# A change to a kernel

A Trainium2 kernel in raw Bass. Each change is traced through the code before it is run; then its result is given, and at the end why.

## The inputs

From the reference program:

~~~python
kernel_name = 'mk_gnn_ffn_d1_gnn_r8_eb9bb8'
~~~

The reference program's inputs, by name, type and shape:

~~~text
x: float32 [6250, 256]
src: int32 [100000]
dst: int32 [100000]
edge_weight: float32 [100000]
L0_gnn_Wq1: float32 [256, 256]
L0_gnn_bq1: float32 [256]
L0_gnn_Wk1: float32 [256, 256]
L0_gnn_bk1: float32 [256]
L0_gnn_Wv1: float32 [256, 256]
L0_gnn_bv1: float32 [256]
L0_gnn_We1: float32 [1, 256]
L0_gnn_Wskip1: float32 [256, 256]
L0_gnn_bskip1: float32 [256]
L0_gnn_Wbeta1: float32 [768, 1]
L0_gnn_Wq2: float32 [256, 256]
L0_gnn_bq2: float32 [256]
L0_gnn_Wk2: float32 [256, 256]
L0_gnn_bk2: float32 [256]
L0_gnn_Wv2: float32 [256, 256]
L0_gnn_bv2: float32 [256]
L0_gnn_We2: float32 [1, 256]
L0_gnn_Wskip2: float32 [256, 256]
L0_gnn_bskip2: float32 [256]
L0_gnn_Wbeta2: float32 [768, 1]
L0_ffn_gate_w: float32 [256, 8]
L0_ffn_gate_b: float32 [8]
L0_ffn_w1: float32 [8, 256, 1024]
L0_ffn_b1: float32 [8, 1024]
L0_ffn_w2: float32 [8, 1024, 256]
L0_ffn_b2: float32 [8, 256]
~~~

## The kernel

This version passes the check below. Parts that the changes do not touch are left out, as marked.

~~~python
from contextlib import ExitStack
import numpy as np
import concourse.bass as bass
from concourse import mybir
F32 = mybir.dt.float32
I32 = mybir.dt.int32
ALU = mybir.AluOpType
ACT = mybir.ActivationFunctionType
AX = mybir.AxisListType.X
ds = bass.ds
P = 128
NODES, EDGES, D, HEADS = 6250, 100000, 256, 8
HD = D // HEADS
LAYERS = 3
J = 4
SE = P * J
SUPER = -(-EDGES // SE)
# ... lines 18 to 27 stand in the diff
QX = 2 * D + HEADS
BIG = 1e30
HUGE = 1e38
SCALE = float(HD) ** -0.5
FAR = 1 << 20
START = 1
EXPERTS, FF = 8, 1024
CAP = max(1, -(-5 * NODES // (4 * EXPERTS)))
# ... lines 36 to 42 stand in the diff
    def at(self, iteration):
        assert self.n in (0, self.per), (self.n, self.per)
        self.base, self.n = iteration * self.per + self.start, 0
    def inc(self, ins):
        self.n += 1
        ins.then_inc(self.sem, 1)
    def wait(self):
        self.eng.wait_ge(self.sem, self.base + self.n)
    def link(self, ins):
        self.inc(ins)
        self.wait()
KB = 13
KACT = 4
SEMAPHORES = ""
def build(nc, a, out):
    dram = lambda name, shape, dt=F32: nc.dram_tensor(name, shape, dt, kind="Internal").ap()
# ... lines 59 to 66 stand in the diff
    y_dram = dram("y_dram", (EXPERTS * 2 * HALF, D))
    with ExitStack() as ctx:
        def sb(name, shape, dt=F32):
            return ctx.enter_context(nc.sbuf_tensor("s_" + name, shape, dt))
# ... lines 71 to 74 left out
        psQ = pb("psQ", [P, 4, 512])
        psG = pb("psG", [P, 512])
# ... lines 77 to 83 stand in the diff
        iota_c = sb("iota_c", [P, 1])
        ident = sb("ident", [P, P])
        tri = sb("tri", [P, P])
        ones = sb("ones", [P, P])
        selA = sb("selA", [PB, HEADS])
# ... lines 89 to 119 stand in the diff
        lhs2 = sb("lhs2", [HEADS, U, HEADS])
        ccol = sb("ccol", [PB, 1])
        gd = sb("gd", [PB, 1])
# ... lines 123 to 134 stand in the diff
        rden = sb("rden", [P, 2, HEADS])
# ... lines 136 to 140 left out
        mv = sb("mv", [P, 2, 2])
# ... lines 142 to 148 stand in the diff
            n = int(np.prod(shape))
            assert at + n <= room, (at, n)
            names = " ".join(f"d{i}" for i in range(len(shape)))
            flat = of[:, at:at + n]
            if dt is not None:
                flat = flat.bitcast(dt)
            if len(shape) == 1:
                return flat, at + n
            return flat.rearrange(f"p ({names}) -> p {names}",
                                  **{f"d{i}": x for i, x in enumerate(shape)}), at + n
# ... lines 159 to 164 left out
        dloc, o = view(o, 2, SE)
        res2, o = view(o, 2, SE + 1)
# ... lines 167 to 187 stand in the diff
        qxb, o = view(o, 2, QX)
# ... lines 189 to 202 left out
        kv_in = [[sem(f"kv_in_{r}_{i}") for i in range(U)] for r in range(2)]
        q_in = [sem(f"q_in_{i}") for i in range(U)]
# ... lines 205 to 208 left out
        pst = [sem(f"proj_stored_{i}") for i in range(2)]
# ... lines 210 to 234 stand in the diff
        NGATE = NBLK * EXPERTS
# ... lines 236 to 243 left out
        run, o = view(o, NBLK, EXPERTS, of=accT, room=ACCN)
# ... lines 245 to 248 left out
        base, o = view(o, NBLK, of=accT, room=ACCN)
# ... lines 250 to 263 left out
        xsc, _ = view(o, EU, D)
        yb, _ = view(o1, CT, D)
# ... lines 266 to 537 left out
        def _(sp):
            sp.dma_start(lastI[0:KH, :], a["last"].to_broadcast([KH, SUPER - 1])).then_inc(s["last_in"], 16)
            sp.wait_ge(s["steps_ready"], 1)
            for g in range(2):
                for h in range(HEADS):
                    sp.dma_start(res_dram[g * KH * HEADS + h:(g + 1) * KH * HEADS:HEADS, :],
                                 res2[0:KH, g, :]).then_inc(s["setup_st"], 16)
                for i in range(3):
                    sp.dma_start(meta_dram[i:i + 1, g * KH:(g + 1) * KH].rearrange("a k -> k a"),
# ... lines 547 to 553 stand in the diff
            sp.wait_ge(s["setup_st"], 2 * (HEADS + 3) * 16 + 16)
# ... lines 555 to 563 left out
            with sp.Fori(0, LAYERS) as l:
# ... lines 565 to 569 left out
                sp.dma_start(we_bc[:, :], a["we"][ds(l, 1), :].to_broadcast([P, D])).then_inc(s["w_in"], 16)
# ... lines 571 to 573 left out
                with sp.Fori(0, PAIRS) as m:
                    for r in range(2):
                        sp.wait_ge(s["tr_done"], l * NBLK + m * 2 + r + 1)
                        sp.dma_start(hb[:, r, :], h_dram[ds((m * 2 + r) * P, P), :]).then_inc(hb_in[r], 16)
# ... lines 578 to 595 stand in the diff
                with sp.Fori(0, LOOPS) as m:
                    for r in range(EU):
                        sp.wait_ge(s["hout_ready"], l * PAIRS + m * EU + r + 1)
                        sp.dma_start(xr[:, r, :, :], qx_dram[ds((m * EU + r) * 2 * P, 2 * P), 0:D]
                                     .rearrange("(n p) d -> p n d", n=2)).then_inc(xr_in[r], 16)
# ... lines 601 to 611 stand in the diff
            pool.iota(part_i[:, 1:3], [[KH, 2]], base=0, channel_multiplier=1).then_inc(s["iotas"], 1)
            pool.iota(sel_i[0:PB, 0:HEADS], [[-1, HEADS]], base=0, channel_multiplier=1).then_inc(s["iotas"], 1)
            pool.iota(sel_i[0:PB, HEADS:HEADS + U], [[-HEADS, U]], base=0, channel_multiplier=1
                      ).then_inc(s["iotas"], 1)
            pool.iota(sel_i[0:HEADS, HEADS + U:], [[0, U], [1, HEADS]], base=0, channel_multiplier=-1
                      ).then_inc(s["iotas"], 1)
            pool.memset(ones[:, :], 1.0).then_inc(s["iotas"], 1)
            pool.memset(Us[:, :], 0.0).then_inc(s["iotas"], 1)
            pool.memset(G[:, :, :, :, :].rearrange("p r i j n -> p (r i j n)"), 0.0).then_inc(s["zeros"], 1)
            pool.wait_ge(s["zeros"], 1)
            ZW = 2 * U * J * P
            flat_slots = slots_dram.rearrange("(p r) d -> p (r d)", p=P)
            for i in range(ZERO_DMAS):
                pool.dma_start(flat_slots[:, i * ZW:(i + 1) * ZW], G[:, :, :, :, :].rearrange(
                    "p r i j n -> p (r i j n)")).then_inc(s["zero_st"], 16)
            pool.wait_ge(s["t_ready"], 1)
            for g in range(2):
                for name, dst in (("dst", rawI), ("src", srcR), ("ew", ewF)):
                    pool.indirect_dma_start(dst[0:KH, g, :], None, a[name],
                                            bass.IndirectOffsetOnAxis(ap=tI[0:KH, g:g + 1], axis=0)
# ... lines 632 to 637 left out
            with pool.Fori(0, LAYERS) as l:
# ... lines 639 to 643 left out
                pool.memset(accT[:, :], 0.0).then_inc(s["acc_zero"], 1)
                with pool.Fori(0, PAIRS) as m:
                    for r in range(2):
                        pool.wait_ge(s["pout"], l * NBLK + m * 2 + r + 1)
                        pool.dma_start(kv_dram[ds((m * 2 + r) * P, P), :], kvb[:, r, :]).then_inc(pst[r], 16)
                        pool.dma_start(qx_dram[ds((m * 2 + r) * P, P), :], qxb[:, r, :]).then_inc(pst[r], 16)
# ... lines 650 to 670 stand in the diff
                        pool.wait_ge(s["hout_ready"], l * PAIRS + m * EU + r + 1 + EU)
# ... lines 672 to 675 left out
        def _(act):
# ... lines 677 to 681 left out
            act.wait_ge(s["zero_st"], ZERO_DMAS * 16)
            with act.Fori(0, LAYERS) as l:
                with act.Fori(0, PAIRS) as m:
                    for r in range(2):
                        gi = l * NBLK + m * 2 + r
                        act.wait_ge(s["tr_done"], gi + 1 + 2)
# ... lines 688 to 734 stand in the diff
                        act.wait_ge(s["z_ready"], l * PAIRS + m * EU + r + 1)
                        act.activation(ez[:, :], zc[:, :], ACT.Exp, scale=-1.0).then_inc(s["z_exp"], 1)
            moe_act(act)
        @block.tensor
        def _(pe):
            pe.wait_ge(s["steps_ready"], 1)
            for g in range(2):
                for i, arr in enumerate((srcF, dloc, ewF)):
                    bank = (psQ[:, 0, :], psQ[:, 1, :], psQ[:, 2, :], psQ[:, 3, :], psG[:, :], psA[:, :])[3 * g + i]
                    for j in range(J):
                        last = pe.transpose(bank[:, j * P:j * P + KH], arr[0:KH, g, j:SE:J], ident[0:KH, 0:KH])
                    last.then_inc(s["setup_t"], 1)
            pe.wait_ge(s["setup_done"], 1)
            with pe.Fori(0, LAYERS) as l:
                pe.wait_ge(s["w_in"], (l + 1) * (7 * 16))
                held(pe)
                with pe.Fori(0, PAIRS) as m:
                    for r in range(2):
# ... lines 753 to 755 left out
                        for c in range(2):
                            last = pe.transpose(psG[:, c * P:(c + 1) * P], hb[:, r, c * P:(c + 1) * P], ident[:, :])
                        last.then_inc(s["tr_done"], 1)
                        pe.wait_ge(s["hT_done"], gi + 1 + START)
                        pe.wait_ge(s["ev_done"], gi + 1)
                        for half in range(2):
                            for c in range(2):
                                last = pe.matmul(psQ[:, 2 * r + half, :], hT[:, r, c, :],
# ... lines 764 to 833 stand in the diff
        def _(dve):
            setup = Chain(dve, s["setup_chain"])
# ... lines 836 to 887 left out
            r_first, r_last, r_blk, cont, whole, t0, t1, t2, t3, crs = [x[0:HEADS, :] for x in row]
# ... lines 889 to 896 stand in the diff
            dve.tensor_scalar(dn8[:, :], cont, 1.0, BIG, ALU.subtract, ALU.mult)
            dve.tensor_scalar(dd8[:, :], whole, 1.0, BIG, ALU.subtract, ALU.mult)
# ... lines 899 to 930 left out
            with dve.Fori(0, LAYERS) as l:
# ... lines 932 to 936 left out
                def project(m, first):
                    for r in range(2):
# ... lines 939 to 944 left out
                        dve.tensor_tensor(qxb[:, r, 0:2 * D], psQ[:, 2 * r + 1, :], bias_bc[:, 2 * D:],
                                          ALU.add).then_inc(s["ev_done"], 1)
                        dve.wait_ge(s["ev_done"], gi + 1 + 2)
                        pc.link(dve.tensor_tensor(qprod, qxb[:, r, D:2 * D], we_bc[:, :], ALU.mult))
                        dve.tensor_reduce(qxb[:, r, 2 * D:QX], qprod.rearrange("p (h d) -> p h d", h=HEADS),
                                          AX, ALU.add).then_inc(s["pout"], 1)
# ... lines 951 to 971 stand in the diff
                    cb.at(bn.g)
                    dve.wait_ge(s["res_in"], (bn.g + 1) * 16)
                    dve.wait_ge(s["at_done"], bn.g + 1)
                    cb.link(dve.tensor_tensor_scan(F1[:, :], res[:, 0:SE], psT[0:PB, :], -BIG, ALU.add, ALU.max))
# ... lines 976 to 984 stand in the diff
                def maxima_3(bn):
                    dve.wait_ge(s["max_down"], bn.g + 1)
                    cb.link(dve.tensor_copy(ccol[:, :], psB[0:PB, 32:33]))
                    cb.link(dve.tensor_tensor_scan(F2[:, :], res[:, 0:SE], psT[0:PB, :], ccol[:, 0:1],
                                                   ALU.add, ALU.max))
                    cb.inc(dve.tensor_tensor_scan(M[:, ::-1], res[:, SE:0:-1], F2[:, ::-1], -BIG,
                                                  ALU.add, ALU.max))
                    cb.wait()
                    dve.sem_inc(s["scanned"], 1)
                    cb.inc(dve.tensor_tensor(Dm[:, :], psT[0:PB, :], M[:, :], ALU.subtract))
                    cb.inc(dve.tensor_tensor(gd[:, :], ccol[:, :], M[:, 0:1], ALU.subtract))
                def maxima_4(bn):
                    cb.inc(dve.tensor_scalar(crossOH[:, :], iota_r[0:PB, :], crossc[:, ds(bn.B, 1)], None,
                                             ALU.is_equal))
# ... lines 999 to 1048 stand in the diff
                ep = Chain(dve, s["ep_chain"], 12)
                with dve.Fori(0, LOOPS) as m:
                    for r in range(EU):
                        it = l * PAIRS + m * EU + r
# ... lines 1053 to 1059 stand in the diff
                        ep.inc(dve.tensor_tensor(tew[:, :, :], two[:, :, :, HD + 1], rden[:, :, :], ALU.mult))
                        ep.link(dve.tensor_tensor(split(ov), two[:, :, :, 0:HD], bc(rden[:, :, :]), ALU.mult))
# ... lines 1062 to 1114 left out
~~~

## The check

Each version is built for the chip and then run in the instruction-level simulator with its race detector on. The run must end, and the outputs must be finite and agree with the reference within bounds. A version can fail by a data race, a semaphore race, a deadlock, NaN or inf, wrong values, a read of memory that it has not written, or a refusal by the build. The simulator fills memory that was never written with NaN and refuses most reads of bytes that still belong to an earlier tile. The race detector takes semaphore waits and drains, with what follows from them, as order. Queue order serves between TensorE's matmuls and transposes, except in the row-tile case below; on another engine it does not order a compute instruction's write after an earlier compute instruction's read, whatever the distance. It also counts as data races, when nothing orders them, two engines on one PSUM bank and 32-partition quadrant, reads included; two matmuls from different row tiles of one tiling mode into one bank and quadrant; and two Pool instructions in which different Q7 cores both read or both write the same 16 partitions, the cores being counted from each operand's start partition. A wait on an engine's compute instruction covers its earlier compute instructions. Most reads of SBUF or PSUM bytes last written under another tensor's name are refused, padding included.

## Change 1, to the kernel above

~~~diff
--- before.py
+++ after.py
@@ -18,10 +18,13 @@
 NBLK = 50
 REAL_BLK = -(-NODES // P)
 NPAD = NBLK * P
-U = 4
+U = 5
 STEPS = -(-(SUPER + REAL_BLK - 1) // U) * U
 NB = STEPS // U
-KH = STEPS // 2
+RS = 2 * U
+LAG = 7
+KH = -(-STEPS // 2)
+SLOTS = 2 * KH
 PB = U * HEADS
 AW = HD + 2
 QW = D + HEADS
@@ -36,7 +39,7 @@
 CAPP = 1024
 CT = CAPP // P
 HALF = 489
-assert NB % 2 == 1 and NBLK % 10 == 0 and 2 * HALF >= CAP and STEPS % 2 == 0
+assert NB % 2 == 1 and NBLK % 10 == 0 and 2 * HALF >= CAP
 class Chain:
     def __init__(self, eng, sem, per=None, start=0):
         self.eng, self.sem, self.per, self.start, self.base, self.n = eng, sem, per, start, start, 0
@@ -59,8 +62,8 @@
     h_dram = dram("h_dram", (NPAD, D))
     kv_dram = dram("kv_dram", (NPAD, 2 * D))
     qx_dram = dram("qx_dram", (NPAD, QX))
-    res_dram = dram("res_dram", (STEPS * HEADS, SE + 1))
-    meta_dram = dram("meta_dram", (4, STEPS))
+    res_dram = dram("res_dram", (SLOTS * HEADS, SE + 1))
+    meta_dram = dram("meta_dram", (4, SLOTS))
     x2_dram = dram("x2_dram", (NPAD, D))
     xn_dram = dram("xn_dram", (NPAD, D))
     slots_dram = dram("slots_dram", (EXPERTS * CAPP, D))
@@ -77,7 +80,6 @@
         psA = pb("psA", [P, 512])
         psT = pb("psT", [P, 512])
         psB = pb("psB", [P, 512])
-        iota_i = sb("iota_i", [P, SUPER], I32)
         part_i = sb("part_i", [P, 4], I32)
         sel_i = sb("sel_i", [P, HEADS + U + U * HEADS], I32)
         iota_r = sb("iota_r", [P, P])
@@ -89,31 +91,29 @@
         selB = sb("selB", [PB, U])
         selD = sb("selD", [HEADS, U, HEADS])
         e8 = sb("e8", [P, EXPERTS])
-        srcI = sb("srcI", [P, STEPS, J], I32)
-        ndl = sb("ndl", [P, STEPS, J])
-        ewT = sb("ewT", [P, STEPS, J])
-        dn8 = sb("dn8", [HEADS, STEPS])
-        dd8 = sb("dd8", [HEADS, STEPS])
-        blkI = sb("blkI", [1, STEPS], I32)
+        srcI = sb("srcI", [P, SLOTS, J], I32)
+        ndl = sb("ndl", [P, SLOTS, J])
+        ewT = sb("ewT", [P, SLOTS, J])
+        dn8 = sb("dn8", [HEADS, SLOTS])
+        dd8 = sb("dd8", [HEADS, SLOTS])
+        blkI = sb("blkI", [1, SLOTS], I32)
         crossc = sb("crossc", [PB, NB])
         accT = sb("acc", [P, NBLK * HEADS * AW])
         acc = accT[:, :].rearrange("p (b h w) -> p b h w", b=NBLK, h=HEADS)
+        accF = accT[:, :].rearrange("p (b w) -> p b w", b=NBLK)
         RING = 2 * U * J * 2 * D
         ringT = sb("ring", [P, RING])
         kv = ringT[:, :].rearrange("p (r s j w) -> p r s j w", r=2, s=U, j=J)
         G = sb("G", [P, 2, U, J, P])
         OH = sb("OH", [P, 2, J, P])
         qring = sb("qring", [P, U, QW])
-        prod = sb("prod", [P, 2, J, D])
-        al1 = sb("al1", [P, 2, J, HEADS])
-        al2 = sb("al2", [P, 2, J, HEADS])
+        prod = sb("prod", [P, J, HEADS, HD + 1])
         alpha = sb("alpha", [P, 2, J, U, HEADS])
         res = sb("res", [PB, SE + 1])
         F1 = sb("F1", [PB, SE])
         F2 = sb("F2", [PB, SE])
         M = sb("M", [PB, SE])
-        Dm = sb("Dm", [PB, SE])
-        pT = sb("pT", [PB, SE])
+        Dm, pT = F1, F2
         LB = sb("LB", [PB, U])
         Us = sb("Us", [HEADS, U + 1])
         cc = sb("cc", [HEADS, U])
@@ -123,12 +123,11 @@
         gx = sb("gx", [PB, 1])
         gm = sb("gm", [PB, PB])
         crossOH = sb("crossOH", [PB, P])
-        pB = sb("pB", [P, J, U, HEADS])
-        fB = sb("fB", [P, U, HEADS])
+        pB = sb("pB", [P, 2, J, U, HEADS])
+        fB = sb("fB", [P, 2, U, HEADS])
         W = sb("W", [P, 2, J, HEADS, AW])
         idxb = sb("idxb", [P, 2, U, J], I32)
         we_bc = sb("we_bc", [P, D])
-        wb_bc = sb("wb_bc", [P, 3, D])
         wA = sb("wA", [P, D])
         wB = sb("wB", [P, D])
         den = sb("den", [P, 2, HEADS])
@@ -142,7 +141,6 @@
         ve = sb("ve", [P, 2])
         sd = sb("sd", [P, 2])
         rstd = sb("rstd", [P, 2])
-        lastI = sb("lastI", [P, SUPER - 1], I32)
         tI = sb("tI", [P, 2], I32)
         small3 = sb("small3", [P, 2, 3])
         def view(at, *shape, of=ringT, room=RING, dt=None):
@@ -167,21 +165,24 @@
         posA, o = view(o, SUPER - 1)
         cmpT, o = view(o, SUPER - 1)
         kcol, o = view(o, 2)
+        iota_i, o = view(o, SUPER, dt=I32)
+        lastI, o = view(o, SUPER - 1, dt=I32)
         tcol, o = view(o, 2)
         nbc, o = view(o, 2)
         o += o % 2
         row = [None] * 10
         for i in range(10):
-            row[i], _ = view(i * STEPS, STEPS, of=accT, room=NBLK * HEADS * AW)
+            row[i], _ = view(i * SLOTS, SLOTS, of=accT, room=NBLK * HEADS * AW)
         EU = 5
         ACCN = NBLK * HEADS * AW
-        o = 10 * STEPS
+        o = 10 * SLOTS
         lx, o = view(o, EU, 2, D, of=accT, room=ACCN)
         ly, o = view(o, EU, 2, D, of=accT, room=ACCN)
         lh, o = view(o, EU, 2, D, of=accT, room=ACCN)
         o = 0
         wcat, o = view(o, 2, 4 * D)
         bias_bc, o = view(o, 4 * D)
+        wb_bc, o = view(o, 3, D)
         hb, o = view(o, 2, D)
         hT, o = view(o, 2, 2, P)
         kvb, o = view(o, 2, 2 * D)
@@ -210,25 +211,37 @@
         PAIRS = NBLK // 2
         LOOPS = PAIRS // EU
         class Batch:
-            def __init__(self, l, B, par, half):
-                self.B, self.par = B, par
-                self.g = l * NB + B
-                self.use = l * ((NB + 1) // 2 if par == 0 else NB // 2) + half
-            def k(self, i):
-                return self.B * U + i
-            def n(self, i):
-                return self.g * U + i
+            def __init__(self, l, m, c):
+                self.B, self.r = m * 2 + c, c % 2
+                self.g = l * NB + self.B
+                self.use = l * ((NB + 1 - self.r) // 2) + (m + c // 2)
+        class Step:
+            def __init__(self, batch, i):
+                self.batch, self.i, self.r, self.use = batch, i, batch.r, batch.use
+                self.k, self.n = batch.B * U + i, batch.g * U + i
+                self.half = (batch.r * U + i) % 2
         def edge_loop(eng, l, body):
-            body(Batch(l, 0, 0, 0), None)
-            with eng.Fori(0, NB // 2) as m:
-                body(Batch(l, m * 2 + 1, 1, m), Batch(l, m * 2, 0, m))
-                body(Batch(l, m * 2 + 2, 0, m + 1), Batch(l, m * 2 + 1, 1, m))
-            body(None, Batch(l, NB - 1, 0, NB // 2))
+            def run(m, c, inside=False):
+                def batch(d):
+                    return Batch(l, m, c + d) if inside or 0 <= c + d < NB else None
+                def step(d):
+                    b = batch(d // U)
+                    return None if b is None else Step(b, d % U)
+                body(step, batch)
+            loops = (NB - 3) // 2
+            for c in range(-1, 2):
+                run(0, c)
+            with eng.Fori(0, loops) as m:
+                for c in range(2, 4):
+                    run(m, c, True)
+            for c in range(2 + 2 * loops, NB + 2):
+                run(0, c)
         def rounds(eng, n, body):
             body(0, True)
             with eng.Fori(1, n) as m:
                 body(m, False)
         ZERO_DMAS = EXPERTS * CAPP * D // (P * 2 * U * J * P)
+        split = lambda x: x.rearrange("p n (h d) -> p n h d", h=HEADS)
         flat3 = lambda x: x.rearrange("p b e -> p (b e)")
         def held(eng):
             eng.sem_inc(s["held"], 1)
@@ -547,7 +560,7 @@
                                  small3[0:KH, g, i:i + 1], allow_slow_non_contiguous=True).then_inc(s["setup_st"], 16)
             sp.wait_ge(s["setup_st"], 2 * (HEADS + 3) * 16)
             for i in range(3):
-                sp.dma_start(row[i][0:HEADS, :], meta_dram[i:i + 1, :].to_broadcast([HEADS, STEPS])
+                sp.dma_start(row[i][0:HEADS, :], meta_dram[i:i + 1, :].to_broadcast([HEADS, SLOTS])
                              ).then_inc(s["rows_in"], 16)
             sp.wait_ge(s["rows_ready"], 1)
             sp.dma_start(meta_dram[3:4, :], row[9][0:1, :]).then_inc(s["setup_st"], 16)
@@ -578,18 +591,17 @@
                 for r in range(2):
                     sp.wait_ge(pst[r], (l + 1) * (PAIRS * 32))
                 held(sp)
-                def body(an, bn):
+                def body(step, batch):
+                    an = batch(0)
                     if an is None:
                         return
-                    blocks = []
-                    for i in range(U):
-                        blocks.append(sp.value_load(blkI[0:1, ds(an.k(i), 1)], min_val=0,
-                                                    max_val=NBLK - 1))
-                    for i, b in enumerate(blocks):
-                        sp.wait_ge(s["q_ready"], (an.n(i) + 1) * 2)
-                        sp.dma_start(qring[:, i, :], qx_dram[ds(b * P, P), 2 * D - D:QX]).then_inc(q_in[i], 16)
+                    steps = [step(i) for i in range(U)]
+                    blocks = [sp.value_load(blkI[0:1, ds(x.k, 1)], min_val=0, max_val=NBLK - 1) for x in steps]
+                    for x, b in zip(steps, blocks):
+                        sp.wait_ge(s["q_ready"], (x.n + 1) * 2)
+                        sp.dma_start(qring[:, x.i, :], qx_dram[ds(b * P, P), D:QX]).then_inc(q_in[x.i], 16)
                     sp.wait_ge(s["scanned"], an.g + START)
-                    sp.dma_start(res[:, :], res_dram[ds(an.k(0) * HEADS, PB), :]).then_inc(s["res_in"], 16)
+                    sp.dma_start(res[:, :], res_dram[ds(steps[0].k * HEADS, PB), :]).then_inc(s["res_in"], 16)
                 edge_loop(sp, l, body)
                 sp.wait_ge(s["acc_done"], (l + 1) * STEPS + START)
                 held(sp)
@@ -601,11 +613,13 @@
             moe_sync(sp)
         @block.gpsimd
         def _(pool):
-            for name, n in (("q_ready", 2 * U), ("agg_done", 2 * U), ("v_used", 2 * U), ("qb_free", 2), ("tr_done", 2),
+            for name, n in (("q_ready", 2 * U), ("agg_done", RS), ("v_used", RS), ("k_used", 2), ("et_done", 2),
+                            ("w_dve", RS), ("w_act", RS), ("scaled", RS), ("tr_done", 2),
                             ("mm_done", 2), ("ev_done", 2), ("hout_ready", EU), ("ln_done", EU), ("y_mm", 2 * CT),
                             ("y_ev", 2), ("fo_done", EU)):
                 pool.sem_inc(s[name], n)
-            for name in ("scanned", "hT_done", "pb_done", "w_dve", "acc_done", "oh_done", "chain_B", "act_B", "h_cp"):
+            for name in ("scanned", "hT_done", "pb_done", "alpha_ready", "acc_done", "oh_done", "chain_B", "act_B",
+                         "h_cp"):
                 pool.sem_inc(s[name], START)
             pool.iota(iota_i[:, :], [[1, SUPER]], base=0, channel_multiplier=0).then_inc(s["iotas"], 1)
             pool.iota(part_i[:, 0:1], [[1, 1]], base=0, channel_multiplier=1).then_inc(s["iotas"], 1)
@@ -650,21 +664,23 @@
                 for r in range(2):
                     pool.wait_ge(pst[r], (l + 1) * (PAIRS * 32))
                 held(pool)
-                def body(an, bn):
+                def body(step, batch):
+                    an = batch(0)
                     if an is None:
                         return
                     for i in range(U):
-                        pool.wait_ge(s["v_used"], an.n(i) + 1)
-                        held(pool)
-                        pool.tensor_copy(idxb[:, an.par, i, :], srcI[:, ds(an.k(i), 1), :].rearrange(
-                            "p k j -> p (k j)")).then_inc(s["idx_done"], 1)
-                        pool.wait_ge(s["idx_done"], an.n(i) + 1)
+                        x = step(i)
+                        pool.wait_ge(s["v_used"], x.n + 1)
+                        if i == 0:
+                            held(pool)
+                            pool.tensor_copy(idxb[:, an.r, :, :], srcI[:, ds(x.k, U), :]).then_inc(s["idx_done"], 1)
+                            pool.wait_ge(s["idx_done"], an.g + 1)
                         held(pool)
                         for j in range(J):
                             pool.indirect_dma_start(
-                                kv[:, an.par, i, j, :], None, kv_dram,
-                                bass.IndirectOffsetOnAxis(ap=idxb[:, an.par, i, j:j + 1], axis=0)
-                            ).then_inc(kv_in[an.par][i], 16)
+                                kv[:, an.r, i, j, :], None, kv_dram,
+                                bass.IndirectOffsetOnAxis(ap=idxb[:, an.r, i, j:j + 1], axis=0)
+                            ).then_inc(kv_in[an.r][i], 16)
                 edge_loop(pool, l, body)
                 with pool.Fori(0, LOOPS) as m:
                     for r in range(EU):
@@ -688,47 +704,67 @@
                         act.wait_ge(s["mm_done"], gi + 1)
                         act.activation(hT[:, r, :, :].rearrange("p c t -> p (c t)"), psG[:, 0:D], ACT.Copy
                                        ).then_inc(s["hT_done"], 1)
-                def build_G(an, i):
-                    act.wait_ge(s["agg_done"], an.n(i) + 1)
+                def build_G(x):
+                    act.wait_ge(s["agg_done"], x.n + 1)
                     for j in range(J):
-                        act.activation(G[:, an.par, i, j, :], iota_r[:, :], ACT.Abs,
-                                       bias=ndl[:, ds(an.k(i), 1), j]).then_inc(s["g_abs"], 1)
-                    act.wait_ge(s["g_abs"], (an.n(i) + 1) * J)
-                    flat = G[:, an.par, i, :, :].rearrange("p j n -> p (j n)")
+                        act.activation(G[:, x.r, x.i, j, :], iota_r[:, :], ACT.Abs,
+                                       bias=ndl[:, ds(x.k, 1), j]).then_inc(s["g_abs"], 1)
+                    act.wait_ge(s["g_abs"], (x.n + 1) * J)
+                    flat = G[:, x.r, x.i, :, :].rearrange("p j n -> p (j n)")
                     act.activation(flat, flat, ACT.Relu, bias=1.0, scale=-1.0).then_inc(s["g_ready"], 1)
-                def copy_OH(an, i):
-                    act.wait_ge(s["gt_done"], an.n(i) + 1)
-                    act.wait_ge(s["q_ready"], an.n(i) * 2 - 2 + 2 * U)
-                    act.activation(OH[:, i % 2, :, :].rearrange("p j e -> p (j e)"), psG[:, :], ACT.Copy
+                def copy_OH(x):
+                    act.wait_ge(s["gt_done"], x.n + 1)
+                    act.wait_ge(s["q_ready"], x.n * 2 - 2 + 2 * U)
+                    act.activation(OH[:, x.half, :, :].rearrange("p j e -> p (j e)"), psG[:, :], ACT.Copy
                                    ).then_inc(s["oh_done"], 1)
-                def body(an, bn):
-                    if an is not None:
-                        build_G(an, 0)
-                        build_G(an, 1)
-                        for i in range(U - 1):
-                            copy_OH(an, i)
-                            if i + 2 < U:
-                                build_G(an, i + 2)
-                    if bn is not None:
-                        act.wait_ge(s["chain_B"], bn.g * KB + 10 + START)
-                        act.wait_ge(s["pb_done"], bn.g + START)
-                        act.activation(pT[:, :], Dm[:, :], ACT.Exp, scale=SCALE).then_inc(s["act_B"], 1)
-                        act.wait_ge(s["chain_B"], bn.g * KB + 11 + START)
-                        act.activation(gx[:, :], gd[:, :], ACT.Exp, scale=SCALE).then_inc(s["act_B"], 1)
-                    if an is not None:
-                        copy_OH(an, U - 1)
-                    if bn is not None:
-                        act.wait_ge(s["pb_done"], bn.g + 1 + START)
-                        act.wait_ge(s["w_dve"], bn.g * U + START)
-                        act.wait_ge(s["acc_done"], bn.g * U + START)
-                        act.activation(pB[:, :, :, :].rearrange("p j s h -> p (j s h)"),
-                                       psB[:, 128:128 + J * PB], ACT.Copy).then_inc(s["act_B"], 1)
-                        act.activation(fB[:, :, :].rearrange("p s h -> p (s h)"), psB[:, 64:64 + PB], ACT.Copy,
-                                       bias=1.0).then_inc(s["act_B"], 1)
-                        act.wait_ge(s["act_B"], bn.g * KACT + KACT + START)
-                        for i in range(U):
-                            act.wait_ge(s["agg_done"], bn.n(i) - 1 + 2 * U)
-                            act.activation(W[:, i % 2, :, :, HD], pB[:, :, i, :], ACT.Copy).then_inc(s["w_act"], 1)
+                def edge_term(x):
+                    act.wait_ge(s["alpha_ready"], x.n + START)
+                    for jj in range(2):
+                        act.wait_ge(s["k_used"], x.n * 2 + jj + 1 + 2)
+                        for j in (2 * jj, 2 * jj + 1):
+                            last = act.activation(prod[:, j, :, HD], psQ[:, j, D:QW], ACT.Copy,
+                                                  scale=ewT[:, ds(x.k, 1), j])
+                        last.then_inc(s["et_done"], 1)
+                def exponentials(bn):
+                    act.wait_ge(s["chain_B"], bn.g * KB + 10 + START)
+                    act.wait_ge(s["pb_done"], bn.g + START)
+                    act.activation(pT[:, :], Dm[:, :], ACT.Exp, scale=SCALE).then_inc(s["act_B"], 1)
+                    act.wait_ge(s["chain_B"], bn.g * KB + 11 + START)
+                    act.activation(gx[:, :], gd[:, :], ACT.Exp, scale=SCALE).then_inc(s["act_B"], 1)
+                def copy_weights(bn):
+                    act.wait_ge(s["pb_done"], bn.g + 1 + START)
+                    for name in ("w_dve", "w_act", "scaled"):
+                        act.wait_ge(s[name], bn.g * U - U + RS)
+                    act.activation(pB[:, bn.r, :, :, :].rearrange("p j s h -> p (j s h)"),
+                                   psB[:, 128:128 + J * PB], ACT.Copy).then_inc(s["act_B"], 1)
+                    act.activation(fB[:, bn.r, :, :].rearrange("p s h -> p (s h)"), psB[:, 64:64 + PB], ACT.Copy,
+                                   bias=1.0).then_inc(s["act_B"], 1)
+                def weight_column(x):
+                    act.wait_ge(s["act_B"], x.batch.g * KACT + 3 + START)
+                    act.wait_ge(s["agg_done"], x.n - 1 + RS)
+                    act.activation(W[:, x.half, :, :, HD], pB[:, x.r, :, x.i, :], ACT.Copy).then_inc(s["w_act"], 1)
+                def keep_sums(x):
+                    b = act.value_load(blkI[0:1, ds(x.k, 1)], min_val=0, max_val=NBLK - 1)
+                    here = accF[:, ds(b, 1), :].rearrange("p b w -> p (b w)")
+                    act.wait_ge(s["agg_done"], x.n + 1 + RS)
+                    held(act)
+                    act.activation(here, psA[:, 0:HEADS * AW], ACT.Copy).then_inc(s["acc_done"], 1)
+                def body(step, batch):
+                    for i in range(U):
+                        if step(i):
+                            edge_term(step(i))
+                        if i == 1 and batch(-1):
+                            exponentials(batch(-1))
+                        if i == 2 and batch(-1):
+                            copy_weights(batch(-1))
+                        if step(i - LAG - 1):
+                            keep_sums(step(i - LAG - 1))
+                        if step(i - LAG):
+                            weight_column(step(i - LAG))
+                        if step(i + 2):
+                            build_G(step(i + 2))
+                        if step(i + 2):
+                            copy_OH(step(i + 2))
                 edge_loop(act, l, body)
                 with act.Fori(0, LOOPS) as m:
                     for r in range(EU):
@@ -764,70 +800,79 @@
                                                  wcat[:, c, half * 2 * D:(half + 1) * 2 * D],
                                                  start=(c == 0), stop=(c == 1))
                         last.then_inc(s["mm_done"], 1)
-                def turn_G(an, i):
-                    pe.wait_ge(s["g_ready"], an.n(i) + 1)
-                    pe.wait_ge(s["oh_done"], an.n(i) + START)
+                def turn_G(x):
+                    pe.wait_ge(s["g_ready"], x.n + 1)
+                    pe.wait_ge(s["oh_done"], x.n + START)
                     for j in range(J):
-                        last = pe.transpose(psG[:, j * P:(j + 1) * P], G[:, an.par, i, j, :], ident[:, :])
+                        last = pe.transpose(psG[:, j * P:(j + 1) * P], G[:, x.r, x.i, j, :], ident[:, :])
                     last.then_inc(s["gt_done"], 1)
-                def expand_q(an, i):
-                    pe.wait_ge(s["oh_done"], an.n(i) + 1 + START)
-                    pe.wait_ge(q_in[i], (an.g + 1) * 16)
+                def expand_q(x):
+                    pe.wait_ge(s["oh_done"], x.n + 1 + START)
+                    pe.wait_ge(q_in[x.i], (x.batch.g + 1) * 16)
                     for jj in range(2):
-                        pe.wait_ge(s["qb_free"], an.n(i) * 2 + jj + 1)
+                        pe.wait_ge(s["et_done"], x.n * 2 + jj + 1)
                         for j in (2 * jj, 2 * jj + 1):
-                            last = pe.matmul(psQ[:, j, 0:QW], OH[:, i % 2, j, :], qring[:, i, :],
+                            last = pe.matmul(psQ[:, j, 0:QW], OH[:, x.half, j, :], qring[:, x.i, :],
                                              start=True, stop=True)
                         last.then_inc(s["q_ready"], 1)
-                def body(an, bn):
-                    if an is not None:
-                        turn_G(an, 0)
-                        turn_G(an, 1)
-                        expand_q(an, 0)
-                    if bn is not None:
-                        pe.wait_ge(s["alpha_ready"], (bn.g + 1) * U)
-                        pe.wait_ge(s["chain_B"], bn.g * KB + START)
-                        for j in range(J):
-                            last = pe.transpose(psT[0:PB, j:SE:J], alpha[:, bn.par, j, :, :].rearrange(
-                                "p s h -> p (s h)"), ident[:, :])
-                        last.then_inc(s["at_done"], 1)
-                    if an is not None:
-                        turn_G(an, 2)
-                        expand_q(an, 1)
-                    if bn is not None:
-                        pe.wait_ge(s["act_B"], bn.g * KACT + START)
-                        pe.wait_ge(s["chain_B"], bn.g * KB + 2 + START)
-                        held(pe)
-                        pe.matmul(psB[0:HEADS, 0:U], selA[:, :], LB[:, :], start=True, stop=True
-                                  ).then_inc(s["max_up"], 1)
-                        pe.wait_ge(s["chain_B"], bn.g * KB + 5 + START)
-                        held(pe)
-                        pe.matmul(psB[0:PB, 32:33], lhs2[:, :, :].rearrange("a s h -> a (s h)"), ones[0:HEADS, 0:1],
-                                  start=True, stop=True).then_inc(s["max_down"], 1)
-                    if an is not None:
-                        for i in range(2, U):
-                            if i + 1 < U:
-                                turn_G(an, i + 1)
-                            expand_q(an, i)
-                    if bn is not None:
-                        pe.wait_ge(s["chain_B"], bn.g * KB + KB + START)
-                        held(pe)
-                        pe.matmul(psB[:, 64:64 + PB], crossOH[:, :], gm[:, :], start=True, stop=True)
-                        pe.wait_ge(s["act_B"], bn.g * KACT + 1 + START)
-                        held(pe)
-                        for j in range(J):
-                            last = pe.transpose(psB[:, 128 + j * PB:128 + (j + 1) * PB], pT[:, j:SE:J],
-                                                ident[0:PB, 0:PB])
-                        last.then_inc(s["pb_done"], 1)
-                        for i in range(U):
-                            pe.wait_ge(s["w_dve"], bn.n(i) + 1 + START)
-                            pe.wait_ge(s["w_act"], bn.n(i) + 1)
-                            pe.wait_ge(s["acc_done"], bn.n(i) + START)
-                            for j in range(J):
-                                last = pe.matmul(psA[:, 0:HEADS * AW], G[:, bn.par, i, j, :],
-                                                 W[:, i % 2, j, :, :].rearrange("p h w -> p (h w)"),
-                                                 start=(j == 0), stop=(j == J - 1))
-                            last.then_inc(s["agg_done"], 1)
+                def turn_scores(bn):
+                    pe.wait_ge(s["alpha_ready"], (bn.g + 1) * U + START)
+                    pe.wait_ge(s["chain_B"], bn.g * KB + START)
+                    held(pe)
+                    for j in range(J):
+                        last = pe.transpose(psT[0:PB, j:SE:J], alpha[:, bn.r, j, :, :].rearrange(
+                            "p s h -> p (s h)"), ident[:, :])
+                    last.then_inc(s["at_done"], 1)
+                def maxima_up(bn):
+                    pe.wait_ge(s["act_B"], bn.g * KACT + START)
+                    pe.wait_ge(s["chain_B"], bn.g * KB + 2 + START)
+                    held(pe)
+                    pe.matmul(psB[0:HEADS, 0:U], selA[:, :], LB[:, :], start=True, stop=True
+                              ).then_inc(s["max_up"], 1)
+                def maxima_down(bn):
+                    pe.wait_ge(s["chain_B"], bn.g * KB + 5 + START)
+                    held(pe)
+                    pe.matmul(psB[0:PB, 32:33], lhs2[:, :, :].rearrange("a s h -> a (s h)"), ones[0:HEADS, 0:1],
+                              start=True, stop=True).then_inc(s["max_down"], 1)
+                def turn_weights(bn):
+                    pe.wait_ge(s["chain_B"], bn.g * KB + KB + START)
+                    held(pe)
+                    pe.matmul(psB[:, 64:64 + PB], crossOH[:, :], gm[:, :], start=True, stop=True)
+                    pe.wait_ge(s["act_B"], bn.g * KACT + 1 + START)
+                    held(pe)
+                    for j in range(J):
+                        last = pe.transpose(psB[:, 128 + j * PB:128 + (j + 1) * PB], pT[:, j:SE:J],
+                                            ident[0:PB, 0:PB])
+                    last.then_inc(s["pb_done"], 1)
+                def add_up(x):
+                    b = pe.value_load(blkI[0:1, ds(x.k, 1)], min_val=0, max_val=NBLK - 1)
+                    here = accF[:, ds(b, 1), :].rearrange("p b w -> p (b w)")
+                    pe.wait_ge(s["w_dve"], x.n + 1 + RS)
+                    pe.wait_ge(s["w_act"], x.n + 1 + RS)
+                    pe.wait_ge(s["acc_done"], x.n + START)
+                    for j in range(J):
+                        pe.matmul(psA[:, 0:HEADS * AW], G[:, x.r, x.i, j, :],
+                                  W[:, x.half, j, :, :].rearrange("p h w -> p (h w)"), start=(j == 0), stop=False)
+                    pe.wait_ge(s["scaled"], x.n + 1 + RS)
+                    held(pe)
+                    pe.matmul(psA[:, 0:HEADS * AW], ident[:, :], here, start=False, stop=True
+                              ).then_inc(s["agg_done"], 1)
+                def body(step, batch):
+                    for i in range(U):
+                        if step(i + 1):
+                            expand_q(step(i + 1))
+                        if step(i + 2):
+                            turn_G(step(i + 2))
+                        if i == U - 1 and batch(0):
+                            turn_scores(batch(0))
+                        if i == 0 and batch(-1):
+                            maxima_down(batch(-1))
+                        if i == 1 and batch(-1):
+                            turn_weights(batch(-1))
+                        if step(i - LAG):
+                            add_up(step(i - LAG))
+                        if i == U - 1 and batch(0):
+                            maxima_up(batch(0))
                 edge_loop(pe, l, body)
             moe_pe(pe)
         @block.vector
@@ -889,8 +934,8 @@
             dve.wait_ge(s["rows_in"], 3 * 16)
             dve.tensor_copy(blkI[:, :], r_blk[0:1, :])
             dve.memset(cont[:, 0:1], 0.0)
-            setup.link(dve.tensor_tensor(cont[:, 1:], r_blk[:, 1:], r_blk[:, :STEPS - 1], ALU.is_equal))
-            setup.link(dve.tensor_tensor(t0[:, 1:], r_first[:, 1:], r_last[:, :STEPS - 1], ALU.is_equal))
+            setup.link(dve.tensor_tensor(cont[:, 1:], r_blk[:, 1:], r_blk[:, :SLOTS - 1], ALU.is_equal))
+            setup.link(dve.tensor_tensor(t0[:, 1:], r_first[:, 1:], r_last[:, :SLOTS - 1], ALU.is_equal))
             setup.link(dve.tensor_tensor(cont[:, 1:], cont[:, 1:], t0[:, 1:], ALU.mult))
             setup.link(dve.tensor_tensor(whole, r_first, r_last, ALU.is_equal))
             setup.link(dve.tensor_tensor(whole, whole, cont, ALU.mult))
@@ -951,21 +996,19 @@
                 rounds(dve, PAIRS, project)
                 dve.wait_ge(s["acc_zero"], l + 1)
                 dve.wait_ge(s["cross_in"], U * 16)
-                def scores(an, i):
+                def scores(x):
+                    dve.wait_ge(s["alpha_ready"], x.n + START)
                     for jj in range(2):
-                        dve.wait_ge(s["q_ready"], an.n(i) * 2 + jj + 1 + 2 * U)
+                        dve.wait_ge(s["q_ready"], x.n * 2 + jj + 1 + 2 * U)
                         if jj == 0:
-                            dve.wait_ge(kv_in[an.par][i], (an.use + 1) * (16 * J))
+                            dve.wait_ge(kv_in[x.r][x.i], (x.use + 1) * (16 * J))
                         jr = slice(2 * jj, 2 * jj + 2)
-                        dve.tensor_tensor(prod[:, i % 2, jr, :], psQ[:, jr, 0:D], kv[:, an.par, i, jr, 0:D], ALU.mult)
-                        dve.tensor_tensor(al2[:, i % 2, jr, :], psQ[:, jr, D:QW],
-                                          ewT[:, ds(an.k(i), 1), jr].rearrange("p k j -> p (k j)").unsqueeze(2)
-                                          .to_broadcast([P, 2, HEADS]), ALU.mult).then_inc(s["qb_free"], 1)
-                    dve.wait_ge(s["qb_free"], (an.n(i) + 1) * 2 + 2)
-                    dve.tensor_reduce(al1[:, i % 2, :, :], prod[:, i % 2, :, :].rearrange("p j (h d) -> p j h d", h=HEADS),
-                                      AX, ALU.add).then_inc(s["chain_A"], 1)
-                    dve.wait_ge(s["chain_A"], an.n(i) + 1)
-                    dve.tensor_tensor(alpha[:, an.par, :, i, :], al1[:, i % 2, :, :], al2[:, i % 2, :, :], ALU.add
+                        dve.tensor_tensor(prod[:, jr, :, 0:HD], split(psQ[:, jr, 0:D]),
+                                          split(kv[:, x.r, x.i, jr, 0:D]), ALU.mult).then_inc(s["k_used"], 1)
+                def reduce_scores(x):
+                    dve.wait_ge(s["k_used"], (x.n + 1) * 2 + 2)
+                    dve.wait_ge(s["et_done"], (x.n + 1) * 2 + 2)
+                    dve.tensor_reduce(alpha[:, x.r, :, x.i, :], prod[:, :, :, :], AX, ALU.add
                                       ).then_inc(s["alpha_ready"], 1)
                 cb = Chain(dve, s["chain_B"], KB, START)
                 def maxima_1(bn):
@@ -976,9 +1019,9 @@
                     cb.inc(dve.tensor_scalar(LB[:, :], selB[:, :], F1[:, SE - 1:SE], None, ALU.mult))
                 def maxima_2(bn):
                     dve.wait_ge(s["max_up"], bn.g + 1)
-                    cb.link(dve.tensor_tensor_scan(Us[:, 1:], dd8[:, ds(bn.k(0), U)], psB[0:HEADS, 0:U], Us[:, 0:1],
+                    cb.link(dve.tensor_tensor_scan(Us[:, 1:], dd8[:, ds(bn.B * U, U)], psB[0:HEADS, 0:U], Us[:, 0:1],
                                                    ALU.add, ALU.max))
-                    cb.link(dve.tensor_tensor(cc[:, :], Us[:, 0:U], dn8[:, ds(bn.k(0), U)], ALU.add))
+                    cb.link(dve.tensor_tensor(cc[:, :], Us[:, 0:U], dn8[:, ds(bn.B * U, U)], ALU.add))
                     cb.inc(dve.tensor_tensor(lhs2[:, :, :], selD[:, :, :],
                                              cc[:, :].unsqueeze(2).to_broadcast([HEADS, U, HEADS]), ALU.mult))
                     cb.inc(dve.tensor_copy(Us[:, 0:1], Us[:, U:U + 1]))
@@ -999,50 +1042,40 @@
                     dve.wait_ge(s["act_B"], bn.g * KACT + 2 + START)
                     cb.inc(dve.scalar_tensor_tensor(gm[:, :], ident[0:PB, 0:PB], gx[:, 0:1], ident[0:PB, 0:PB],
                                                     ALU.mult, ALU.subtract))
-                def weigh(bn, i):
-                    dve.wait_ge(s["act_B"], bn.g * KACT + 3 + START)
-                    dve.wait_ge(s["agg_done"], bn.n(i) - 1 + 2 * U)
-                    dve.tensor_tensor(W[:, i % 2, :, :, 0:HD],
-                                      kv[:, bn.par, i, :, D:2 * D].rearrange("p j (h d) -> p j h d", h=HEADS),
-                                      pB[:, :, i, :].unsqueeze(3).to_broadcast([P, J, HEADS, HD]), ALU.mult
+                def weigh(x):
+                    dve.wait_ge(s["act_B"], x.batch.g * KACT + 3 + START)
+                    dve.wait_ge(s["agg_done"], x.n - 1 + RS)
+                    dve.tensor_tensor(W[:, x.half, :, :, 0:HD], split(kv[:, x.r, x.i, :, D:2 * D]),
+                                      pB[:, x.r, :, x.i, :].unsqueeze(3).to_broadcast([P, J, HEADS, HD]), ALU.mult
                                       ).then_inc(s["v_used"], 1)
-                    dve.tensor_tensor(W[:, i % 2, :, :, HD + 1], pB[:, :, i, :],
-                                      ewT[:, ds(bn.k(i), 1), :].rearrange("p k j -> p (k j)").unsqueeze(2)
+                    dve.tensor_tensor(W[:, x.half, :, :, HD + 1], pB[:, x.r, :, x.i, :],
+                                      ewT[:, ds(x.k, 1), :].rearrange("p k j -> p (k j)").unsqueeze(2)
                                       .to_broadcast([P, J, HEADS]), ALU.mult).then_inc(s["w_dve"], 1)
-                def add_up(bn, i):
-                    b = dve.value_load(blkI[0:1, ds(bn.k(i), 1)], min_val=0, max_val=NBLK - 1)
+                def rescale(x):
+                    b = dve.value_load(blkI[0:1, ds(x.k, 1)], min_val=0, max_val=NBLK - 1)
                     here = acc[:, ds(b, 1), :, :].rearrange("p b h w -> p (b h) w")
-                    dve.wait_ge(s["act_B"], bn.g * KACT + 4 + START)
-                    dve.wait_ge(s["acc_done"], bn.n(i) + START)
-                    dve.tensor_tensor(here, here, fB[:, i, :].unsqueeze(2).to_broadcast([P, HEADS, AW]), ALU.mult
-                                      ).then_inc(s["scaled"], 1)
-                    dve.wait_ge(s["scaled"], bn.n(i) + 1)
-                    dve.wait_ge(s["agg_done"], bn.n(i) + 1 + 2 * U)
-                    dve.tensor_tensor(here, here, psA[:, 0:HEADS * AW].rearrange("p (h w) -> p h w", h=HEADS),
-                                      ALU.add).then_inc(s["acc_done"], 1)
-                def body(an, bn):
-                    if an is not None:
-                        scores(an, 0)
-                    if bn is not None:
-                        maxima_1(bn)
-                    if an is not None:
-                        scores(an, 1)
-                    if bn is not None:
-                        maxima_2(bn)
-                    if an is not None:
-                        for i in range(2, U - 1):
-                            scores(an, i)
-                    if bn is not None:
-                        maxima_3(bn)
-                    if an is not None:
-                        scores(an, U - 1)
-                    if bn is not None:
-                        maxima_4(bn)
-                        weigh(bn, 0)
-                        for i in range(U):
-                            if i + 1 < U:
-                                weigh(bn, i + 1)
-                            add_up(bn, i)
+                    dve.wait_ge(s["act_B"], x.batch.g * KACT + 4 + START)
+                    dve.wait_ge(s["acc_done"], x.n + START)
+                    dve.tensor_tensor(here, here, fB[:, x.r, x.i, :].unsqueeze(2).to_broadcast([P, HEADS, AW]),
+                                      ALU.mult).then_inc(s["scaled"], 1)
+                def body(step, batch):
+                    for i in range(U):
+                        if step(i):
+                            scores(step(i))
+                        if i == 0 and batch(-1):
+                            maxima_2(batch(-1))
+                        if step(i - LAG):
+                            weigh(step(i - LAG))
+                        if step(i):
+                            reduce_scores(step(i))
+                        if i == 1 and batch(-1):
+                            maxima_4(batch(-1))
+                        if step(i - LAG):
+                            rescale(step(i - LAG))
+                        if i == 0 and batch(-1):
+                            maxima_3(batch(-1))
+                        if i == U - 1 and batch(0):
+                            maxima_1(batch(0))
                 edge_loop(dve, l, body)
                 dve.wait_ge(s["acc_done"], (l + 1) * STEPS + START)
                 held(dve)
@@ -1053,7 +1086,6 @@
                         ep.at(it)
                         two = acc[:, ds((m * EU + r) * 2, 2), :, :]
                         bc = lambda x: x.unsqueeze(3).to_broadcast([P, 2, HEADS, HD])
-                        split = lambda x: x.rearrange("p n (h d) -> p n h d", h=HEADS)
                         over = lambda w: w[:, :].unsqueeze(1).to_broadcast([P, 2, D])
                         ep.link(dve.tensor_scalar(den[:, :, :], two[:, :, :, HD], 1e-16, None, ALU.add))
                         ep.link(dve.reciprocal(rden[:, :, :], den[:, :, :]))
~~~

### Trace

1. Hunks, in order.
- Constants: U 4→5, new RS, LAG and SLOTS, KH rounded up. The even-STEPS assert goes.
- res_dram and meta_dram widen to SLOTS.
- `iota_i`, `lastI` and `wb_bc` become views of the ring. Dm and pT alias F1 and F2. prod gains a 33rd column; al1 and al2 go. pB and fB are doubled.
- Batch, Step and edge_loop are rewritten as a step pipeline.
- SP, Pool, ACT, PE and DVE bodies are reordered. Initial counts for k_used, et_done, w_dve, w_act, scaled and alpha_ready change.
- Accumulation of acc moves to PE (identity matmul) and ACT (keep_sums).
- `ZERO_DMAS` and `ZW` stand unedited but contain U.

2. Constants. SUPER = 196 and REAL_BLK = 49, so 244 steps are needed. STEPS = 245, NB = 49 (odd), KH = 123, SLOTS = 246, PB = 40. Setup transposes end at column 3*128+123 = 507, inside a bank. In psB, columns 0:5, 32, 64:104 and 128:288 are disjoint. `ds(x.k, U)` ends at 245, under 246.

3. edge_loop coverage. loops = 23. Static c = -1, 0, 1; dynamic batches 2 to 47; tail c = 48, 49, 50. At c = 50, `step(i - LAG - 1)` gives -8, -7, -6, which are batch 48 steps 2, 3, 4. The last sum is kept. For `use`, r = 0 has 25 batches per layer and r = 1 has 24, matching `(NB + 1 - self.r) // 2`.

4. psQ. `expand_q` waits et_done >= 2n+jj+1 with 2 initial: pair jj of step n-1 has been copied by ACT. That copy waited k_used >= 2n+jj+1, which is DVE's read of the same pair. PE, DVE and ACT thus take each bank in turn. prod's reuse is held by `alpha_ready` >= n+START on both writers.

5. Does PE against ACT cycle? At slot i, PE's expand_q(i+1) needs edge_term(i), the first ACT item, which needs scores(i), the first DVE item. turn_G(i+2) needs build_G(i+2), after keep_sums(i-8), whose add_up was in PE slot i-1. copy_OH(i+2) follows turn_G in the same slot. add_up(i-7) needs keep_sums(i-8), already passed. No cycle.

6. Batch work. maxima_up(B) ends PE body B, after turn_scores; maxima_2 is in DVE slot 0 of the next body, and maxima_down on PE precedes maxima_3. exponentials sit in ACT slot 1, and maxima_4 follows reduce_scores(1), which needs only ACT's earlier edge_term(1). turn_weights is PE slot 1, copy_weights ACT slot 2, the first weigh DVE slot 2. This drains.

7. Aliases. Chain numbers are F1=1, LB=2, 3 to 6 in maxima_2, ccol=7, F2=8, M=9, Dm=10, gd=11, then 12 and 13. Dm overwrites F1 after `cb.wait()`, past LB's read. ACT writes pT over F2 at chain 10, past M's read. The next F1 write waits at_done, and PE had passed turn_weights' act_B wait before that. Closed.

8. idxb. One copy now overwrites five index rows after v_used >= n+1, which names only weigh(n-10). Could gathers n-9 to n-6 still be reading? weigh(n-10) follows scores(n-3) on DVE, and scores waited kv_in up to n-3. The Trainium skill (DMA: Bandwidth & Descriptors) takes the full completion count as proof of landing, so those gathers are finished.

9. Accumulator. rescale(n) waits keep_sums(n-1); the identity matmul waits `scaled`; keep_sums(n) waits agg_done n+1+RS. The psA group starts with start=True and stays alone in its bank. At a layer boundary step 244 and the next step 0 share half 0, but ACT has passed keep_sums(244) and DVE acc_done. G slots need n-10, which agg_done >= n+1 with 10 initial gives.

10. Space. Visible tensors, in bytes per partition: ring 81920, acc 54400, G 20480, srcI/ndl/ewT 11808, W 8704, F1/F2/M 6144, qring 5280, prod 4224, OH 4096, we_bc/wA/wB 3072, dn8/dd8/blkI 2952, res 2052, the rest about 6870. The sum is about 212000 against about 208 KiB. The left-out lines 136 to 140 add an unknown amount, so this stays a risk.

11. Zeroing of slots_dram. `ZERO_DMAS = EXPERTS * CAPP * D // (P * 2 * U * J * P)` is 2097152 // 655360. With U = 4 the divisor was 524288 and the result exactly 4. Now the quotient is 3.2 and the floor is 3.

12. `ZW = 2 * U * J * P` = 5120. flat_slots has 8192*256/128 = 16384 columns. The three DMAs write 0:15360, leaving 1024 columns, or 4 rows of every 64. ACT's `zero_st` wait, ZERO_DMAS*16 = 48, matches three DMAs, so nothing stalls and nothing notices.

13. Do other writes fill those rows? Each expert has 1024 rows and CAP = ceil(31250/32) = 977. Rows 1020 to 1023 of each expert lie above CAP and are in the unzeroed set. Lower ones (956 to 959, 892 to 895 and so on) are filled only if the expert is that full, while the mean for 6250 nodes over 8 experts is about 781.

14. Are they read? The expert code is left out. Visible signs are `CT = CAPP // P` = 8, `yb` shaped (CT, D) and y_mm's initial 2*CT: eight full 128-row tiles per expert. That amounts to all 1024 rows. Such a load takes bytes never written, which hold NaN. Only rows of real tokens may be gathered back, so the NaN may stay off the output, but the unwritten read remains.

15. Weighing. The pipeline, aliases and semaphores close. The space total cannot be finished. The shortened zeroing is certain arithmetic on every schedule; its effect rests on full-tile expert loads, which the printed shapes indicate. Forecast: the run gets through the graph layers and fails when the expert phase reads slot rows that neither the zeroing nor a token wrote.

Verdict before the run: it reads memory that it has not written, or goes out of bounds (chance of passing: 13 in 100).

### Result

The version failed with a data race.

~~~text
RaceCondition: Single-core race (core 0)
READ(s_Us) without proper synchronization with prior op WRITE(s_Us) which is DVE instruction #605, but this READ is only synchronized with DVE instructions through #602.
Prior Instruction I-7794 : DVE TensorScalarPtr out=[dt.float32@s_Us_set+1:[[6, 8], [1, 5]]] in=[dt.float32@s_dd8_set:R[DVE_tmp_7799][[246, 8], [1, 5]], dt.float32@s_Us_set:[[6, 8], [1, 1]], dt.float32@psB_set:[[512, 8], [1, 5]]] op0=AluOpType.add reverse0=False op1=AluOpType.max reverse1=False apply_transpose=False is_tensor_scalar_addr=False is_scalar_tensor_tensor=True is_tensor_tensor_scan=True negate_second_output=False  update:S[chain_B]++1
Current Instruction I-7804 : DVE TensorTensor out=[dt.float32@s_cc_set:[[5, 8], [1, 5]]] in=[dt.float32@s_Us_set:[[6, 8], [1, 5]], dt.float32@s_dn8_set:R[DVE_tmp_7805][[246, 8], [1, 5]]] op=AluOpType.add  update:S[chain_B]++1
~~~

## Trying a fix

The trace did not find this. DVE #605 is the scan in `maxima_2` that writes `Us`; the next instruction reads `Us` for `cc`, ordered only through #602, likely the `LB` write covered by `max_up`. `cb.link` should have ordered them with `wait_ge(self.sem, self.base + self.n)`. Change 1 calls `maxima_1(batch(0))`, which holds `cb.at(bn.g)`, at the end of one body and `maxima_2(batch(-1))` in the next. Tracing body c = 2 inside Fori therefore keeps the base of static batch 1. From m = 1 on, batch 2m+1 waits for a count long passed. Tail c = 48 likewise keeps a base built on the closed loop's m. A repair must rebuild the base from the batch in hand while keeping n = 2. The head of `maxima_2` does so for `maxima_3` and `maxima_4` too, which follow in the same body.

~~~diff
--- before.py
+++ after.py
@@ -1019,4 +1019,5 @@
                     cb.inc(dve.tensor_scalar(LB[:, :], selB[:, :], F1[:, SE - 1:SE], None, ALU.mult))
                 def maxima_2(bn):
+                    cb.base = bn.g * KB + START
                     dve.wait_ge(s["max_up"], bn.g + 1)
                     cb.link(dve.tensor_tensor_scan(Us[:, 1:], dd8[:, ds(bn.B * U, U)], psB[0:HEADS, 0:U], Us[:, 0:1],
~~~

With the base rebuilt, the wait after the scan asks for bn.g * KB + 3 + START in every iteration and in the tail, and later waits of the batch follow suit. No count changes, no space is added, and the assert in `at` still sees n = 13. The main risk is the fault of steps 11 to 14: three zeroing DMAs leave 1024 columns of `flat_slots` unwritten, which full-tile expert loads would likely read. That makes a second failure more likely than a pass. Chance of passing: 24 in 100.

The patched version produced NaN or inf.

~~~text
NonfiniteError: slots_dram has 4096 nan elements, 1.5625%
~~~

### A second try, on top of the first

The race is gone, and the fault it hid now shows, found in steps 11 to 14. The message counts 4096 NaN elements of `slots_dram`, 1.5625%, hence of 262144 = `CAPP` * `D`: likely a read of one whole expert, with 16 NaN rows. `ZERO_DMAS` floors 2097152 // 655360 to 3, and `ZW` = 5120, so columns 15360:16384 of `flat_slots` stay unwritten, rows 60 to 63 of every 64. In one expert that is 16 groups of 4; if tokens fill the lower 12, rows 828 to 831, 892 to 895, 956 to 959 and 1020 to 1023 remain, exactly 16. U = 5 set it off. A repair must cover all 16384 columns: round the count up to 4, derive `ZW` = 4096 from it and cut the source to match. The `zero_st` waits printed follow `ZERO_DMAS`.

~~~diff
--- before.py
+++ after.py
@@ -241,5 +241,5 @@
             with eng.Fori(1, n) as m:
                 body(m, False)
-        ZERO_DMAS = EXPERTS * CAPP * D // (P * 2 * U * J * P)
+        ZERO_DMAS = -(-EXPERTS * CAPP * D // (P * 2 * U * J * P))
         split = lambda x: x.rearrange("p n (h d) -> p n h d", h=HEADS)
         flat3 = lambda x: x.rearrange("p b e -> p (b e)")
@@ -634,9 +634,9 @@
             pool.memset(G[:, :, :, :, :].rearrange("p r i j n -> p (r i j n)"), 0.0).then_inc(s["zeros"], 1)
             pool.wait_ge(s["zeros"], 1)
-            ZW = 2 * U * J * P
+            ZW = EXPERTS * CAPP * D // (P * ZERO_DMAS)
             flat_slots = slots_dram.rearrange("(p r) d -> p (r d)", p=P)
             for i in range(ZERO_DMAS):
                 pool.dma_start(flat_slots[:, i * ZW:(i + 1) * ZW], G[:, :, :, :, :].rearrange(
-                    "p r i j n -> p (r i j n)")).then_inc(s["zero_st"], 16)
+                    "p r i j n -> p (r i j n)")[:, 0:ZW]).then_inc(s["zero_st"], 16)
             pool.wait_ge(s["t_ready"], 1)
             for g in range(2):
~~~

Four DMAs of 4096 columns write 0:16384 exactly, and the source slice fits the 5120 zeroed columns of `G`. The shape is the one the kernel had with U = 4. ACT now waits for 64 before it touches `G`, matching four increments of 16. No tensor grows. The run already reached a read of the slots, so the graph layer before it held; what remains open is left-out expert code and the final comparison. Chance of passing: 88 in 100.

The patched version passed the check.

The runs confirm the rebuilt base, since the race went, and the three zeroing edits together; none of those three was tested alone, and the patched version was not run on a chip. Both faults are cured, with no wait added and U = 5 kept. "so the graph layer before it held" claimed too much: reaching the slots proved no values. That a whole expert was read guesses at left-out code.

## Why change 1 failed

The rule is the checker's, confirmed by the first message: an engine's read of its own write needs a drain, or a wait that covers that write, either directly or through a later instruction or another engine's wait. Before the change, `maxima_1` to `maxima_4` ran on one `bn` in one body, so `cb.at` kept the base current.

The second rule: for most reads, the memory read must have been written. With U = 4 the zeroing division was exact.

A chip is likely harmed by the race too (not run): the Trainium skill's VectorE page measures same-engine read-after-write as stale without a semaphore, including a `[P,1]` scalar such as `ccol` is here.

The trace in hindsight. Step 7 went wrong: it took "Chain numbers are F1=1, LB=2, 3 to 6 in maxima_2" as threshold values and closed the alias on `cb.wait()`, without evaluating `self.base + self.n` for a loop trip. With l = 0 and m = 1 the first link of `maxima_2` waits for 14 + 3 = 17, while batch 3 needs 40 + 3 = 43. Step 6 looks only at stalls and does not test the wait values. Step 3 counted the loop's batches but never put the Python-held base beside them. The printed `at`, its call in `maxima_1`, and `body` calling `maxima_2(batch(-1))` before `maxima_1(batch(0))` showed it.

Steps 11 to 13 count the short zeroing correctly, and the run after the first try bears out that it fails the check: `slots_dram` held NaN. Step 14's full-tile reads agree with that message but still rest on left-out code. Step 15 foresaw this second fault and ranked it first, while the race came earlier. It was false where it said that the pipeline, aliases and semaphores close and that the run gets through the graph layers: the race is in the edge loop of those layers. Step 10 left the space total as a risk; the patched version passed with the same tensors.

To carry over. When a software pipeline moves parts of a batch into another traced body, evaluate every wait whose base sits in Python state on the second loop trip and after the loop, and check that the base was set from that body's own batch expression. When a constant changes, also recompute each unedited division that contains it and check that the pieces still cover the whole.
